# Early Gelu activation before the wait in the expert-tile loop, and a reworked end of the tile load and store loop

A Trainium2 kernel in raw Bass, reviewed for correctness before it was run.

## The reference

~~~python
import numpy as np
import jax
import jax.numpy as jnp
def _softmax(x, axis=-1):
    return jax.nn.softmax(x, axis=axis)
def _gelu(x):
    return jax.nn.gelu(x, approximate=True)
def _silu(x):
    return jax.nn.silu(x)
def _sigmoid(x):
    return jax.nn.sigmoid(x)
def _layernorm(x, axis=-1, eps=1e-05):
    m = jnp.mean(x, axis=axis, keepdims=True)
    v = jnp.var(x, axis=axis, keepdims=True)
    return (x - m) / jnp.sqrt(v + eps)
def _scatter_add(tgt, idx, src, axis=0):
    return tgt.at[idx].add(src)
def _segment_sum(src, seg, n):
    return jax.ops.segment_sum(src, seg, n)
kernel_name = 'mk_gps_d1_gnn_r32_cba17b'
def setup_inputs(seed: int=0):
    np.random.seed(seed)
    _w = jnp.asarray
    def _rec_inputs():
        import jax
        import jax.numpy as jnp
        _gk = jax.random.key(seed)
        x = -8.776e-05 + 1 * jax.random.normal(jax.random.fold_in(_gk, 1), (625, 256), jnp.float32)
        _s = jax.random.randint(jax.random.fold_in(_gk, 2), (10000,), 0, 625, jnp.int32)
        _d = jax.random.randint(jax.random.fold_in(_gk, 3), (10000,), 0, 625, jnp.int32)
        _loop = jnp.arange(625, dtype=jnp.int32)
        src = jnp.concatenate([_s, _d, _loop])
        dst = jnp.concatenate([_d, _s, _loop])
        _o = jnp.argsort(dst, stable=True)
        src = src[_o]
        dst = dst[_o]
        edge_weight = jax.random.uniform(jax.random.fold_in(_gk, 12), (20625,), jnp.float32, 0.0, 0.999998)
        return (x, src, dst, edge_weight)
    x, src, dst, edge_weight = _rec_inputs()
    def _L0_gnn_setup():
        import jax, jax.numpy as jnp
        import numpy as np
        N = 625
        E = 10000
        D_IN = 256
        D_OUT = 256
        BN_EPS = 1e-05
        def _batchnorm(h, gamma, beta):
            mean = jnp.mean(h, axis=0)
            var = jnp.var(h, axis=0)
            return (h - mean) * jax.lax.rsqrt(var + BN_EPS) * gamma + beta
        key = jax.random.key(seed)
        ks = jax.random.split(key, 10)
        x = jax.random.normal(ks[0], (N, D_IN), dtype=jnp.float32)
        edge_index = jax.random.randint(ks[1], (2, E), 0, N, dtype=jnp.int64)
        edge_weight = jax.random.uniform(ks[2], (E,), dtype=jnp.float32)
        s1 = 1.0 / np.sqrt(D_IN)
        s2 = 1.0 / np.sqrt(D_OUT)
        W1 = jax.random.uniform(ks[3], (D_IN, D_OUT), minval=-s1, maxval=s1, dtype=jnp.float32)
        b1 = jax.random.uniform(ks[4], (D_OUT,), minval=-s1, maxval=s1, dtype=jnp.float32)
        g1 = jnp.ones((D_OUT,), jnp.float32)
        be1 = jnp.zeros((D_OUT,), jnp.float32)
        W2 = jax.random.uniform(ks[5], (D_OUT, D_OUT), minval=-s2, maxval=s2, dtype=jnp.float32)
        b2 = jax.random.uniform(ks[6], (D_OUT,), minval=-s2, maxval=s2, dtype=jnp.float32)
        g2 = jnp.ones((D_OUT,), jnp.float32)
        be2 = jnp.zeros((D_OUT,), jnp.float32)
        eps = jnp.zeros((1,), jnp.float32)
        return {'x': x, 'edge_index': edge_index, 'edge_weight': edge_weight, 'W1': W1, 'b1': b1, 'g1': g1, 'be1': be1, 'W2': W2, 'b2': b2, 'g2': g2, 'be2': be2, 'eps': eps}
    _L0_gnn_all = _L0_gnn_setup()
    _L0_gnn_in = {k: v for k, v in _L0_gnn_all.items() if k in ('W1', 'b1', 'g1', 'be1', 'W2', 'b2', 'g2', 'be2', 'eps')}
    del _L0_gnn_all
    def _L0_mix_setup():
        import jax, jax.numpy as jnp
        import numpy as np
        A, Bc, Cc = (0.5, 1.0, 1.0)
        H = 8
        EPS = 1e-12
        def _normalize(t):
            n = jnp.linalg.norm(t, axis=-1, keepdims=True)
            return t / jnp.maximum(n, EPS)
        key = jax.random.key(seed)
        ks = jax.random.split(key, 5)
        B, N, C = (8, 64, 256)
        D = C // H
        x = jax.random.normal(ks[0], (B, N, C), dtype=jnp.float32)
        Wqkv = jax.random.normal(ks[1], (3 * H * D, C), dtype=jnp.float32) * 0.02
        bqkv = jnp.zeros((3 * H * D,), dtype=jnp.float32)
        Wproj = jax.random.normal(ks[2], (C, H * D), dtype=jnp.float32) * 0.02
        bproj = jnp.zeros((C,), dtype=jnp.float32)
        temperature = jnp.ones((1, H, 1, 1), dtype=jnp.float32)
        return {'x': x, 'Wqkv': Wqkv, 'bqkv': bqkv, 'Wproj': Wproj, 'bproj': bproj, 'temperature': temperature}
    _L0_mix_all = _L0_mix_setup()
    _L0_mix_in = {k: v for k, v in _L0_mix_all.items() if k in ('Wqkv', 'bqkv', 'Wproj', 'bproj', 'temperature')}
    del _L0_mix_all
    def _L0_ffn_setup():
        import jax, jax.numpy as jnp
        import numpy as np
        B, T, D, H, E = (16, 128, 256, 512, 8)
        key = jax.random.key(seed)
        ks = jax.random.split(key, 5)
        x = jax.random.normal(ks[0], (B, T, D), dtype=jnp.float32)
        gate_w = jax.random.normal(ks[1], (D, E), dtype=jnp.float32) * 0.02
        gate_b = jnp.zeros((E,), dtype=jnp.float32)
        W1 = jax.random.normal(ks[2], (E, D, H), dtype=jnp.float32) * 0.02
        b1 = jnp.zeros((E, H), dtype=jnp.float32)
        W2 = jax.random.normal(ks[3], (E, H, D), dtype=jnp.float32) * 0.02
        b2 = jnp.zeros((E, D), dtype=jnp.float32)
        return {'x': x, 'gate_w': gate_w, 'gate_b': gate_b, 'W1': W1, 'b1': b1, 'W2': W2, 'b2': b2}
    _L0_ffn_all = _L0_ffn_setup()
    _L0_ffn_in = {k: v for k, v in _L0_ffn_all.items() if k in ('gate_w', 'gate_b', 'W1', 'b1', 'W2', 'b2')}
    del _L0_ffn_all
    return {'x': x, 'src': src, 'dst': dst, 'edge_weight': edge_weight, 'L0_gnn_W1': _L0_gnn_in['W1'], 'L0_gnn_b1': _L0_gnn_in['b1'], 'L0_gnn_g1': _L0_gnn_in['g1'], 'L0_gnn_be1': _L0_gnn_in['be1'], 'L0_gnn_W2': _L0_gnn_in['W2'], 'L0_gnn_b2': _L0_gnn_in['b2'], 'L0_gnn_g2': _L0_gnn_in['g2'], 'L0_gnn_be2': _L0_gnn_in['be2'], 'L0_gnn_eps': _L0_gnn_in['eps'], 'L0_mix_Wqkv': _L0_mix_in['Wqkv'], 'L0_mix_bqkv': _L0_mix_in['bqkv'], 'L0_mix_Wproj': _L0_mix_in['Wproj'], 'L0_mix_bproj': _L0_mix_in['bproj'], 'L0_mix_temperature': _L0_mix_in['temperature'], 'L0_ffn_gate_w': _L0_ffn_in['gate_w'], 'L0_ffn_gate_b': _L0_ffn_in['gate_b'], 'L0_ffn_W1': _L0_ffn_in['W1'], 'L0_ffn_b1': _L0_ffn_in['b1'], 'L0_ffn_W2': _L0_ffn_in['W2'], 'L0_ffn_b2': _L0_ffn_in['b2']}
def reference(x, src, dst, edge_weight, L0_gnn_W1, L0_gnn_b1, L0_gnn_g1, L0_gnn_be1, L0_gnn_W2, L0_gnn_b2, L0_gnn_g2, L0_gnn_be2, L0_gnn_eps, L0_mix_Wqkv, L0_mix_bqkv, L0_mix_Wproj, L0_mix_bproj, L0_mix_temperature, L0_ffn_gate_w, L0_ffn_gate_b, L0_ffn_W1, L0_ffn_b1, L0_ffn_W2, L0_ffn_b2):
    import jax
    import jax.numpy as jnp
    def _L0_gnn_ref(x, edge_index, edge_weight, W1, b1, g1, be1, W2, b2, g2, be2, eps):
        import jax, jax.numpy as jnp
        import numpy as np
        N = 625
        E = 10000
        D_IN = 256
        D_OUT = 256
        BN_EPS = 1e-05
        def _batchnorm(h, gamma, beta):
            mean = jnp.mean(h, axis=0)
            var = jnp.var(h, axis=0)
            return (h - mean) * jax.lax.rsqrt(var + BN_EPS) * gamma + beta
        src = edge_index[0]
        dst = edge_index[1]
        msg = edge_weight[:, None] * x[src]
        agg = jax.ops.segment_sum(msg, dst, num_segments=N)
        out = agg + (1.0 + eps[0]) * x
        h = out @ W1 + b1
        h = _batchnorm(h, g1, be1)
        h = h @ W2 + b2
        h = _batchnorm(h, g2, be2)
        return h
    def _L0_mix_ref(x, Wqkv, bqkv, Wproj, bproj, temperature):
        import jax, jax.numpy as jnp
        import numpy as np
        A, Bc, Cc = (0.5, 1.0, 1.0)
        H = 8
        EPS = 1e-12
        def _normalize(t):
            n = jnp.linalg.norm(t, axis=-1, keepdims=True)
            return t / jnp.maximum(n, EPS)
        B, N, C = x.shape
        D = C // H
        scale = float(D) ** 0.25
        qkv = (x @ Wqkv.T + bqkv).reshape(B, N, 3, H, D)
        qkv = jnp.transpose(qkv, (2, 0, 3, 1, 4))
        q, k, v = (qkv[0], qkv[1], qkv[2])
        q = q * scale
        v1 = jnp.concatenate([jnp.ones((B, H, N, 1), dtype=v.dtype), v], axis=-1)
        qn = _normalize(q) * (scale * temperature)
        kn = _normalize(k) * scale
        vN = v1 / N
        kv_mod = jnp.einsum('bhni,bhnj,bhne->bhije', kn, kn, vN)
        kv = jnp.einsum('bhnd,bhne->bhde', kn, vN)
        vsum = jnp.sum(vN, axis=-2)[:, :, None, :]
        y = A * jnp.einsum('bhni,bhnj,bhije->bhne', qn, qn, kv_mod) + scale ** 2 * Bc * jnp.einsum('bhnd,bhde->bhne', qn, kv) + scale ** 4 * Cc * vsum
        y_norm, y = (y[..., :1], y[..., 1:])
        y = y / y_norm
        out = jnp.transpose(y, (0, 2, 1, 3)).reshape(B, N, H * D)
        return out @ Wproj.T + bproj
    def _L0_ffn_ref(x, gate_w, gate_b, W1, b1, W2, b2):
        import jax, jax.numpy as jnp
        import numpy as np
        B, T, D, H, E = (16, 128, 256, 512, 8)
        Bb, Tt, Dd = x.shape
        Ee = gate_w.shape[1]
        xf = x.reshape(-1, Dd)
        N = xf.shape[0]
        logits = xf @ gate_w + gate_b
        probs = jax.nn.softmax(logits, axis=-1)
        top2_vals, top2_idx = jax.lax.top_k(probs, 2)
        cw = jnp.zeros((N, Ee), dtype=xf.dtype).at[jnp.arange(N)[:, None], top2_idx].add(top2_vals)
        def step(acc, params):
            w1, bb1, w2, bb2, we = params
            h = jax.nn.gelu(xf @ w1 + bb1, approximate=False)
            y = h @ w2 + bb2
            return (acc + we[:, None] * y, None)
        out, _ = jax.lax.scan(step, jnp.zeros_like(xf), (W1, b1, W2, b2, cw.T))
        return out.reshape(Bb, Tt, Dd)
    edge_index = jnp.stack([src, dst])
    xn = _layernorm(x, axis=-1)
    x = x + _L0_gnn_ref(xn, edge_index, edge_weight, L0_gnn_W1, L0_gnn_b1, L0_gnn_g1, L0_gnn_be1, L0_gnn_W2, L0_gnn_b2, L0_gnn_g2, L0_gnn_be2, L0_gnn_eps) + _L0_mix_ref(xn[None], L0_mix_Wqkv, L0_mix_bqkv, L0_mix_Wproj, L0_mix_bproj, L0_mix_temperature)[0]
    x = x + _L0_ffn_ref(_layernorm(x, axis=-1)[None], L0_ffn_gate_w, L0_ffn_gate_b, L0_ffn_W1, L0_ffn_b1, L0_ffn_W2, L0_ffn_b2)[0]
    return x
_drawn_inputs = setup_inputs
def setup_inputs(seed=0):
    import zlib
    import numpy as np
    out = dict(_drawn_inputs(seed))
    spreads = {'L0_gnn_g1': (1.0, 0.2),
     'L0_gnn_be1': (0.0, 0.8),
     'L0_gnn_g2': (1.0, 0.2),
     'L0_gnn_be2': (0.0, 0.1),
     'L0_mix_bqkv': (0.0, 0.387),
     'L0_mix_bproj': (0.0, 0.1),
     'L0_mix_temperature': (1.0, 0.6),
     'L0_ffn_gate_b': (0.0, 0.62),
     'L0_ffn_b1': (0.0, 0.8),
     'L0_ffn_b2': (0.0, 0.452)}
    factors = {'L0_gnn_b1': 8.0,
     'L0_gnn_b2': 8.0,
     'L0_mix_Wqkv': 8.0,
     'L0_mix_Wproj': 2.706,
     'L0_ffn_gate_w': 2.803,
     'L0_ffn_W1': 4.149,
     'L0_ffn_W2': 3.916}
    for name, (base, spread) in spreads.items():
        noise = np.random.default_rng([zlib.crc32(name.encode()), seed]).standard_normal(out[name].shape)
        drawn = base * np.exp(spread * noise) if base else spread * noise
        out[name] = jnp.asarray(drawn.astype(out[name].dtype))
    for name, factor in factors.items():
        out[name] = (out[name] * factor).astype(out[name].dtype)
    return out
~~~

## The kernel before

This version passed the check below.

Parts that the change does not touch are left out, as marked.

~~~python
from contextlib import ExitStack
import concourse.bass as bass
from concourse import mybir
F32 = mybir.dt.float32
BF16 = mybir.dt.bfloat16
F16 = mybir.dt.float16
I32 = mybir.dt.int32
ALU = mybir.AluOpType
ACT = mybir.ActivationFunctionType
AX = mybir.AxisListType
RMAX = bass.bass_isa.ReduceOp.max
N = 625
H, D = 8, 32
D1 = D + 1
C = 256
NT, R = 5, 125
KC = C // 128
HALF = 313
NP = 2 * HALF
E = 20625
NX, HID = 8, 512
MC = HID // 128
XTILES = (2 * N - NX) // 128 + NX
XTILES_MIN = -(-2 * N // 128)
SCRATCH = XTILES + 2
EXPERT = KC * HID + MC * C
LN_EPS = 1e-5
GROUP = 7
GROUPS = 3
TILES_REG = GROUP * GROUPS
REGIONS = H
TILES = TILES_REG * REGIONS
REAL_TILES = -(-E // 128)
STEP = 81
WIN = 18
BEFORE = 6
KEYS = WIN * NT
TILE_OFF = [(j * 128 * N) // E for j in range(TILES_REG)]
REG_NODES = TILE_OFF[-1] + WIN
REG_COLS = REG_NODES * NT
AW = STEP * (REGIONS - 1) + REG_NODES
COL = {n: i for i, n in enumerate(["gb1", "gb1_", "gg1", "gg1_", "gbe1", "gbe1_",
                                   "gb2", "gb2_", "gg2", "gg2_", "gbe2", "gbe2_"])}
COL_FB1 = 12
COLS = COL_FB1 + NX * MC
ROW_BQKV, ROW_BPROJ, ROW_GB, ROW_TEMP, ROW_EPS = 0, 768, 1024, 1032, 1040
ROWS = 1041
CST_ID, CST_IOTA, CST_KEY = 0, 128, 256
CST_RANK = CST_KEY + TILES
CST_DST = CST_RANK + NX
CST_TRI = CST_DST + N
CST_THR = CST_TRI + 128
CST_LT = CST_THR + NT
CST_G = CST_LT + NX * NX
CSTS = CST_G + XTILES
SCALE2 = float(D) ** 0.5
SCALE = float(D) ** 0.25
SHIFT = SCALE2
REST = 2.0 * (float(D) - 0.5 * SCALE2 * SCALE2)
def graph_layer(nc, x, esrc, edst, ew, cst, cols, rows, wqkvT, wprojT, gw1, gw2, gatew, fw1, fw2, fb2, out):
    with ExitStack() as ctx:
        def sb(name, shape, dt=F32):
            return ctx.enter_context(nc.sbuf_tensor(name, shape, dt))
        def sem(name):
            return ctx.enter_context(nc.semaphore(name))
        ps = ctx.enter_context(nc.psum_tensor("ps", [128, 8, 512], F32))
        ps16 = ps[:, :, :].bitcast(F16)
        TS = R + 1
        x_sb = sb("x_sb", [R, NT, C])
        cst_sb = sb("cst_sb", [128, CSTS])
        cols_sb = sb("cols_sb", [128, COLS])
        rows_sb = sb("rows_sb", [128, ROWS])
        src_i = sb("src_i", [128, TILES], I32)
        dst_i = sb("dst_i", [128, TILES], I32)
        w_sb = sb("w_sb", [128, TILES])
        wqkv_sb = sb("wqkv_sb", [128, KC, 3 * C])
        wproj_sb = sb("wproj_sb", [128, KC, C])
        gw1_sb = sb("gw1_sb", [128, KC, C])
        gw2_sb = sb("gw2_sb", [128, KC, C])
        gatew_sb = sb("gatew_sb", [128, KC, NX])
        fb2_sb = sb("fb2_sb", [NX, C])
        arena = sb("arena", [128, max(NX * EXPERT, 2 * EXPERT + 2 * NT * NP + TILES_REG * (R + 2 * KEYS))])
        W_WORK = 2 * EXPERT
        W_OH = W_WORK + 2 * NT * NP
        ident = cst_sb[:, CST_ID:CST_ID + 128]
        iota = cst_sb[:, CST_IOTA:CST_IOTA + 128]
        ident16 = sb("ident16", [128, 128], F16)
        stats = sb("stats", [128, NT, 6])
        mv = sb("mv", [128, NT, 2])
        std = sb("std", [128, NT])
        rstd = sb("rstd", [128, NT])
        xn = sb("xn", [R, NT, C])
        xnT = sb("xnT", [128, KC, NP])
        eps_c = sb("eps_c", [128, 1])
        shift_c = sb("shift_c", [128, 1])
        ones = sb("ones", [128, 32])
        rest_c = sb("rest_c", [128, R])
        zeros = sb("zeros", [128, 512], BF16)
        srcf = sb("srcf", [128, TILES])
        dstf = sb("dstf", [128, TILES])
        chunk = sb("chunk", [128, TILES])
        srow = sb("srow", [128, TILES])
        key = sb("key", [128, TILES])
        out_lo = sb("out_lo", [128, TILES])
        out_win = sb("out_win", [128, TILES])
        w_out = sb("w_out", [128, TILES])
        any_p = sb("any_p", [128, 1])
        any_all = sb("any_all", [128, 1])
        flag = sb("flag", [128, 1], I32)
        ohs = arena[:, W_OH:W_OH + TILES_REG * (R + 2 * KEYS)]
        oh_src = ohs[:, 0:TILES_REG * R].rearrange("p (g q r) -> p g q r", g=GROUPS, q=GROUP)
        oh_key = ohs[:, TILES_REG * R:TILES_REG * (R + KEYS)].rearrange("p (g q k) -> p g q k", g=GROUPS, q=GROUP)
        oh_dst = ohs[:, TILES_REG * (R + KEYS):].rearrange("p (g q k) -> p g q k", g=GROUPS, q=GROUP)
        A = sb("A", [R, NT, AW])
        full_dst = oh_key[:, 0:1].rearrange("p g q k -> p (g q k)")
        full_src = sb("full_src", [128, R])
        in_chunk = sb("in_chunk", [128, TILES])
        qk = sb("qk", [R, NT, 2 * C])
        v1 = sb("v1", [R, NT, H, D1])
        ss = sb("ss", [R, NT, 2 * H])
        nrm = sb("nrm", [R, NT, 2 * H])
        qT = sb("qT", [128, H, NP], F16)
        kT = sb("kT", [128, H, NP], F16)
        work = arena[:, W_WORK:W_OH]
        sq = work[0:R, 0:NT * 2 * C].rearrange("p (t c) -> p t c", t=NT)
        split = work[0:R, 0:NT * 4 * C].bitcast(F16).rearrange("p (t a h s d) -> p t a h s d", t=NT, a=2, h=H, s=4)
        P = work[0:R, :].rearrange("p (s k n) -> p s k n", s=2, k=NT)
        temp = sb("temp", [128, 2])
        vrest = sb("vrest", [R, H * D1])
        ysum = sb("ysum", [R, 2, NT, D1])
        rden = sb("rden", [R, 2, NT])
        y = sb("y", [R, NT, C])
        yT = sb("yT", [128, KC, NP])
        eps1 = sb("eps1", [128, 1])
        gT = sb("gT", [128, KC, NP])
        hT = sb("hT", [128, KC, NP])
        bst = sb("bst", [128, KC, 2, 6])
        bmv = sb("bmv", [128, KC, 2])
        bstd = sb("bstd", [128, KC])
        bscale = sb("bscale", [128, KC])
        bshift = sb("bshift", [128, KC])
        btmp = sb("btmp", [128, KC])
        uT = sb("uT", [128, KC, NP])
        acc = sb("acc", [R, NT, C])
        x2n = y
        x2T = xnT
        prob = sb("prob", [R, NT, NX])
        red = sb("red", [R, NT])
        rank1 = sb("rank1", [R, NT, NX])
        tops = sb("tops", [R, 2, NT, NX])
        top1, top2 = tops[:, 0], tops[:, 1]
        rest = sb("rest", [R, NT, NX])
        cw = sb("cw", [R, NT, NX])
        pair = sb("pair", [R, 2, NT, NX])
        wtop = sb("wtop", [R, 2, NT])
        sel = sb("sel", [R, NT, NX], BF16)
        tri = sb("tri", [128, 128], BF16)
        ones16 = sb("ones16", [128, 128], BF16)
        tiles_gt = sb("tiles_gt", [R, NX, NT])
        tiles_e = sb("tiles_e", [R, NX])
        before = sb("before", [R, NX, NX])
        base_e = sb("base_e", [R, NX])
        slot_e = sb("slot_e", [R, NT, NX])
        slot_f = sb("slot_f", [R, 2, NT])
        slot_i = sb("slot_i", [R, 2, NT], I32)
        end_e = sb("end_e", [R, NX])
        past = sb("past", [R, XTILES, NX])
        meta = sb("meta", [R, XTILES + 1])
        meta_i = sb("meta_i", [R, XTILES + 1], I32)
        x_rows = sb("x_rows", [128, C])
        xT_t = sb("xT_t", [128, KC, 128])
        h_rows = sb("h_rows", [128, HID])
        hT_t = sb("hT_t", [128, MC, 128])
        y_rows = sb("y_rows", [128, C])
        got = qk[:, :, :].rearrange("p t (j c) -> p t j c", j=2)
        cwT = sb("cwT", [NX, N])
        cst_in, rows_in, cols_in, edges_in = (sem(n) for n in ("cst_in", "rows_in", "cols_in", "edges_in"))
        x_in = [sem(f"x_in{t}") for t in range(NT)]
        wqkv_in, wsmall_in = sem("wqkv_in"), sem("wsmall_in")
        fw_in = sem("fw_in")
        scratch_zeroed, scattered, tile_in, y_written, out_done = (
            sem(n) for n in ("scratch_zeroed", "scattered", "tile_in", "y_written", "out_done"))
        all_written = sem("all_written")
        gathered = [sem(f"gathered{t}") for t in range(NT)]
        consts_set = sem("consts_set")
        dve_step = sem("dve_step")
        ln_var, ln_std, xn_ready = sem("ln_var"), sem("ln_std"), sem("xn_ready")
        xT_ps, xT_ready = sem("xT_ps"), sem("xT_ready")
        qkv_ps, qkv_ready = sem("qkv_ps"), sem("qkv_ready")
        sq_ready, ss_ready, nrm_ready, qk_normed, hi_ready, lo_ready, split_ready = (
            sem(n) for n in ("sq_ready", "ss_ready", "nrm_ready", "qk_normed", "hi_ready", "lo_ready", "split_ready"))
        qkT_ps, qkT_ready = sem("qkT_ps"), sem("qkT_ready")
        vsum_ps, vrest_ready = sem("vsum_ps"), sem("vrest_ready")
        any_ready, flag_max, flag_ready = (sem(n) for n in ("any_ready", "flag_max", "flag_ready"))
        group_free, src_ready, key_ready, dst_ready = (sem(n) for n in ("group_free", "src_ready", "key_ready", "dst_ready"))
        region_ps, region_added = sem("region_ps"), sem("region_added")
        full_ready, full_used, full_ps, full_added = (sem(n) for n in ("full_ready", "full_used", "full_ps", "full_added"))
        adj_zeroed, adj_ready, chunk_set = sem("adj_zeroed"), sem("adj_ready"), sem("chunk_set")
        scores_ready, squares_ready, pv_done, head_step, y_ready, yT_ps, yT_ready = (
            sem(n) for n in ("scores_ready", "squares_ready", "pv_done", "head_step", "y_ready", "yT_ps", "yT_ready"))
        temp_ready = sem("temp_ready")
        agg_ps, agg_ready = sem("agg_ps"), sem("agg_ready")
        lin_ps, lin_ready, bvar_ready, bstd_ready, bn_ready = (
            sem(n) for n in ("lin_ps", "lin_ready", "bvar_ready", "bstd_ready", "bn_ready"))
        mix_ps, mix_added = sem("mix_ps"), sem("mix_added")
        x2n_ready, x2T_ps, x2T_ready = sem("x2n_ready"), sem("x2T_ps"), sem("x2T_ready")
        gate_ps, logits_ready, exp_ready, cw_ready = sem("gate_ps"), sem("logits_ready"), sem("exp_ready"), sem("cw_ready")
        cwT_ps, cwT_ready, bias_ps = sem("cwT_ps"), sem("cwT_ready"), sem("bias_ps")
        sel_ready, rank_ps, slots_ready, meta_ready, bias_added = (
            sem(n) for n in ("sel_ready", "rank_ps", "slots_ready", "meta_ready", "bias_added"))
        x_turned, xT_copied, up_ps, up_copied, h_turned, gelu_ready, down_ps, y_copied, tile_added = (
            sem(n) for n in ("x_turned", "xT_copied", "up_ps", "up_copied", "h_turned", "gelu_ready", "down_ps",
                             "y_copied", "tile_added"))
        x_slots = nc.dram_tensor("x_slots", (SCRATCH * 128, C), F32, kind="Internal").ap()
        y_slots = nc.dram_tensor("y_slots", (XTILES * 128, C), F32, kind="Internal").ap()
        MIX = (2, 3, 6, 7, 2)
        block = ctx.enter_context(nc.Block())
        @block.sync
        def _(sp):
            for t in range(NT):
                sp.dma_start(x_sb[:, t, :], x[t * R:(t + 1) * R, :]).then_inc(x_in[t], 16)
            sp.dma_start(src_i[:, :], esrc[:, :]).then_inc(edges_in, 16)
            sp.dma_start(dst_i[:, :], edst[:, :]).then_inc(edges_in, 16)
            sp.dma_start(w_sb[:, :], ew[:, :]).then_inc(edges_in, 16)
            sp.dma_start(wqkv_sb[:, :, :], wqkvT.rearrange("(k p) n -> p k n", p=128)).then_inc(wqkv_in, 16)
            sp.dma_start(cols_sb[:, :], cols[:, :]).then_inc(cols_in, 16)
            for dst, src in ((wproj_sb, wprojT), (gw1_sb, gw1), (gw2_sb, gw2), (gatew_sb, gatew)):
                sp.dma_start(dst[:, :, :], src.rearrange("(k p) n -> p k n", p=128)).then_inc(wsmall_in, 16)
            sp.dma_start(fb2_sb[:, :], fb2[:, :]).then_inc(wsmall_in, 16)
            def expert(e):
                sp.dma_start(arena[:, e * EXPERT:e * EXPERT + KC * HID].rearrange("p (k n) -> p k n", k=KC),
                             fw1[e].rearrange("(k p) n -> p k n", p=128)).then_inc(fw_in, 16)
                sp.dma_start(arena[:, e * EXPERT + KC * HID:(e + 1) * EXPERT].rearrange("p (k n) -> p k n", k=MC),
                             fw2[e].rearrange("(k p) n -> p k n", p=128)).then_inc(fw_in, 16)
            expert(0)
            expert(1)
            sp.wait_ge(adj_ready, 1)
            sp.wait_ge(pv_done, H + 2)
            for e in range(2, NX):
                expert(e)
            for slots, n in ((x_slots, SCRATCH), (y_slots, XTILES)):
                sp.dma_start(slots.rearrange("(g p) c -> p g c", p=128),
                             zeros[:, :].bitcast(F32).unsqueeze(1).to_broadcast([128, n, C])).then_inc(scratch_zeroed, 16)
            sp.wait_ge(scattered, 16 * 2 * NT)
            sp.wait_ge(meta_ready, 1)
            n_tiles = sp.value_load(meta_i[0:1, XTILES:XTILES + 1], min_val=XTILES_MIN, max_val=XTILES)
            def load(g, before_it):
                if before_it is not None:
                    sp.wait_ge(x_turned, before_it)
                sp.dma_start(x_rows[:, :], x_slots[bass.ds(g * 128, 128), :]).then_inc(tile_in, 16)
            def store(g):
                sp.wait_ge(y_copied, g + 2)
                sp.dma_start(y_slots[bass.ds(g * 128, 128), :], y_rows[:, :]).then_inc(y_written, 16)
            load(0, None)
            load(1, 1)
            load(2, 2)
            with sp.Fori(0, n_tiles - 1) as g:
                load(g + 3, g + 3)
                store(g)
            all_in = sp.snap(n_tiles * 16 + 32)
            store(n_tiles - 1)
            sp.wait_ge(tile_in, all_in)
            sp.wait_ge(y_written, n_tiles * 16 + 16)
            sp.sem_inc(all_written, 1)
            for t in range(NT):
                sp.wait_ge(tile_added, t + 1)
                sp.dma_start(out[t * R:(t + 1) * R, :], acc[:, t, :]).then_inc(out_done, 16)
            sp.wait_ge(out_done, 16 * NT)
        @block.gpsimd
        def _(pool):
            nc.gpsimd.memset(A[:, :, :], 0.0).then_inc(adj_zeroed, 1)
            for t in range(NT):
                pool.wait_ge(lo_ready, t + 1)
                nc.gpsimd.tensor_copy(split[:, t, 0, :, 2, :], split[:, t, 0, :, 1, :])
                nc.gpsimd.tensor_copy(split[:, t, 1, :, 3, :], split[:, t, 1, :, 1, :]).then_inc(split_ready, 1)
            pool.wait_ge(edges_in, 48)
            with pool.Fori(0, H // 2) as i:
                for n in range(2 * GROUPS):
                    g = n % GROUPS
                    pool.wait_ge(key_ready, i * (2 * GROUPS) + (n + 1))
                    pool.wait_ge(group_free, i * (2 * GROUPS) + (n + 1))
                    wt = w_sb[:, bass.ds(i * (2 * TILES_REG) + n * GROUP, GROUP)]
                    nc.gpsimd.tensor_tensor(oh_dst[:, g], oh_key[:, g], wt.unsqueeze(2).to_broadcast([128, GROUP, KEYS]),
                                            ALU.mult).then_inc(dst_ready, 1)
            pool.wait_ge(any_ready, 1)
            nc.gpsimd.partition_all_reduce(any_all[:, :], any_p[:, :], 128, RMAX).then_inc(flag_max, 1)
            pool.wait_ge(slots_ready, 1)
            pool.wait_ge(x2n_ready, NT)
            pool.wait_ge(scratch_zeroed, 32)
            for t in range(NT):
                for j in range(2):
                    nc.gpsimd.indirect_dma_start(
                        out=x_slots[:, :], out_offset=bass.IndirectOffsetOnAxis(ap=slot_i[:, j, t:t + 1], axis=0),
                        in_=x2n[:, t, :], in_offset=None).then_inc(scattered, 16)
            pool.wait_ge(all_written, 1)
            for t in range(NT):
                for j in range(2):
                    nc.gpsimd.indirect_dma_start(
                        out=got[:, t, j, :], out_offset=None, in_=y_slots[:, :],
                        in_offset=bass.IndirectOffsetOnAxis(ap=slot_i[:, j, t:t + 1], axis=0)).then_inc(gathered[t], 16)
        @block.scalar
        def _(act):
            act.dma_start(cst_sb[:, :], cst[:, :]).then_inc(cst_in, 16)
            act.dma_start(rows_sb[:, :], rows.partition_broadcast(128)).then_inc(rows_in, 16)
            act.wait_ge(consts_set, 8)
            act.wait_ge(ln_var, 1)
            nc.scalar.activation(std[0:R, :], mv[0:R, :, 1], ACT.Sqrt, bias=eps_c[0:R, :]).then_inc(ln_std, 1)
            for t in range(NT):
                act.wait_ge(xT_ps, t + 1)
                nc.scalar.copy(xnT[:, :, t * R:(t + 1) * R],
                               ps[:, 2 + t % 2, 0:KC * R].rearrange("p (m r) -> p m r", m=KC)).then_inc(xT_ready, 1)
            for t in range(NT):
                act.wait_ge(qkv_ready, t + 1)
                nc.scalar.activation(sq[:, t, :], qk[:, t, :], ACT.Square).then_inc(sq_ready, 1)
            act.wait_ge(ss_ready, 1)
            nc.scalar.activation(nrm[:, :, 0:H], ss[:, :, 0:H], ACT.Sqrt, scale=SCALE2).then_inc(nrm_ready, 1)
            nc.scalar.activation(nrm[:, :, H:2 * H], ss[:, :, H:2 * H], ACT.Sqrt).then_inc(nrm_ready, 1)
            for t in range(NT):
                act.wait_ge(qk_normed, t + 1)
                for a in range(2):
                    nc.scalar.copy(split[:, t, a, :, 0::3 - a, :][:, :, 0:2],
                                   qk[:, t, a * C:(a + 1) * C].rearrange("p (h d) -> p h d", d=D)
                                   .unsqueeze(2).to_broadcast([R, H, 2, D])).then_inc(hi_ready, 1)
            for t in range(NT):
                act.wait_ge(qkT_ps, t + 1)
                for a, buf in ((0, qT), (1, kT)):
                    bank = ps16[:, 2 * (t % 2) + a, 0:H * TS].rearrange("p (h r) -> p h r", h=H)
                    nc.scalar.copy(buf[:, :, t * R:(t + 1) * R], bank[:, :, 0:R]).then_inc(qkT_ready, 1)
            act.wait_ge(rows_in, 16)
            with act.Fori(0, H // 2) as i:
                for s in range(2):
                    nc.scalar.copy(temp[0:R, s:s + 1],
                                   rows_sb[0:R, bass.ds(i * 2 + (ROW_TEMP + s), 1)]).then_inc(temp_ready, 1)
                    act.wait_ge(temp_ready, i * 2 + (s + 1))
                    act.wait_ge(pv_done, i * 2 + (s + 1))
                    for kt in range(NT):
                        u = s * NT + kt
                        act.wait_ge(scores_ready, i * (2 * NT) + (u + 1))
                        nc.scalar.activation(P[:, s, kt, :].rearrange("p (a n) -> p a n", a=2),
                                             ps[0:R, 2 + 2 * (u % 2):4 + 2 * (u % 2), 0:HALF], ACT.Square,
                                             bias=shift_c[0:R, :], scale=temp[0:R, s:s + 1]).then_inc(squares_ready, 1)
            def y_out():
                for t in range(NT):
                    act.wait_ge(yT_ps, t + 1)
                    nc.scalar.copy(yT[:, :, t * R:(t + 1) * R],
                                   ps[:, 2 + t % 2, 0:KC * R].rearrange("p (m r) -> p m r", m=KC)).then_inc(yT_ready, 1)
            def linear_out(layer):
                for m in range(KC):
                    act.wait_ge(lin_ps, layer * KC + m + 1)
                    if layer == 1 and m == 0:
                        act.wait_ge(bn_ready, 1)
                    b = cols_sb[:, (COL["gb1"] if layer == 0 else COL["gb2"]) + m:][:, 0:1]
                    nc.scalar.activation(hT[:, m, :].rearrange("p (a n) -> p a n", a=2), ps[:, 4 * m:4 * m + 2, 0:HALF],
                                         ACT.Identity, bias=b).then_inc(lin_ready, 1)
            def bn_std(layer):
                act.wait_ge(bvar_ready, layer + 1)
                nc.scalar.activation(bstd[:, :], bmv[:, :, 1], ACT.Sqrt, bias=eps_c[:, :]).then_inc(bstd_ready, 1)
            act.wait_ge(cols_in, 16)
            y_out()
            linear_out(0)
            bn_std(0)
            linear_out(1)
            bn_std(1)
            act.wait_ge(ln_var, 2)
            nc.scalar.activation(std[0:R, :], mv[0:R, :, 1], ACT.Sqrt, bias=eps_c[0:R, :]).then_inc(ln_std, 1)
            for t in range(NT):
                act.wait_ge(x2T_ps, t + 1)
                nc.scalar.copy(x2T[:, :, t * R:(t + 1) * R],
                               ps[:, t % 2, 0:KC * R].rearrange("p (m r) -> p m r", m=KC)).then_inc(x2T_ready, 1)
            act.wait_ge(logits_ready, 1)
            nc.scalar.activation(prob[:, :, :], prob[:, :, :], ACT.Exp).then_inc(exp_ready, 1)
            act.wait_ge(meta_ready, 1)
            n_tiles = act.value_load(meta_i[0:1, XTILES:XTILES + 1], min_val=XTILES_MIN, max_val=XTILES)
            def gelu(g):
                e = act.value_load(meta_i[0:1, bass.ds(g, 1)], min_val=0, max_val=NX - 1)
                act.wait_ge(h_turned, g + 1)
                for m in range(MC):
                    b = cols_sb[:, bass.ds(e * MC + (COL_FB1 + m), 1)]
                    nc.scalar.activation(hT_t[:, m, :], ps[:, 1, m * 128:(m + 1) * 128], ACT.Gelu,
                                         bias=b).then_inc(gelu_ready, 1)
            with act.Fori(0, n_tiles - 1) as g:
                gelu(g)
            gelu(n_tiles - 1)
        @block.vector
        def _(dve):
            steps = [0]
            def then(ins):
                steps[0] += 1
                ins.then_inc(dve_step, 1)
                dve.wait_ge(dve_step, steps[0])
            nc.vector.memset(eps_c[:, :], LN_EPS).then_inc(consts_set, 1)
            nc.vector.memset(zeros[:, :], 0.0).then_inc(consts_set, 1)
            nc.vector.memset(shift_c[:, :], SHIFT).then_inc(consts_set, 1)
            nc.vector.memset(ones[:, :], 1.0).then_inc(consts_set, 1)
            nc.vector.memset(rest_c[:, :], REST).then_inc(consts_set, 1)
            for buf in (xnT, qT):
                nc.vector.memset(buf[:, :, N:NP], 0.0).then_inc(consts_set, 1)
            nc.vector.memset(v1[:, :, :, D:D1].rearrange("p t h o -> p t (h o)"), 1.0).then_inc(consts_set, 1)
            dve.wait_ge(consts_set, 8)
            def row_norm(src, dst, ready, layer):
                for t in range(NT):
                    if layer == 0:
                        dve.wait_ge(x_in[t], 16)
                    last = nc.vector.bn_stats(stats[0:R, t, :], src[:, t, :])
                then(last)
                for t in range(NT):
                    last = nc.vector.bn_aggr(mv[0:R, t, :], stats[0:R, t, :])
                last.then_inc(ln_var, 1)
                dve.wait_ge(ln_std, layer + 1)
                then(nc.vector.reciprocal(rstd[0:R, :], std[0:R, :]))
                for t in range(NT):
                    nc.vector.tensor_scalar(dst[:, t, :], src[:, t, :], mv[0:R, t, 0:1], rstd[0:R, t:t + 1],
                                            ALU.subtract, ALU.mult).then_inc(ready, 1)
            row_norm(x_sb, xn, xn_ready, 0)
            dve.wait_ge(edges_in, 48)
            dve.wait_ge(cst_in, 16)
            nc.vector.tensor_copy(ident16[:, :], ident)
            nc.vector.tensor_copy(tri[:, :], cst_sb[:, CST_TRI:CST_TRI + 128])
            nc.vector.memset(ones16[:, :], 1.0)
            nc.vector.tensor_copy(srcf[:, :], src_i[:, :])
            then(nc.vector.tensor_copy(dstf[:, :], dst_i[:, :]))
            then(nc.vector.tensor_scalar(chunk[:, :], srcf[:, :], float(R), None, ALU.is_ge))
            for c in range(2, NT):
                then(nc.vector.scalar_tensor_tensor(chunk[:, :], srcf[:, :], float(c * R), chunk[:, :],
                                                    ALU.is_ge, ALU.add))
            nc.vector.scalar_tensor_tensor(srow[:, :], chunk[:, :], -float(R), srcf[:, :], ALU.mult, ALU.add)
            then(nc.vector.scalar_tensor_tensor(key[:, :], dstf[:, :], float(NT), cst_sb[:, CST_KEY:CST_KEY + TILES],
                                                ALU.mult, ALU.add))
            then(nc.vector.tensor_tensor(key[:, :], key[:, :], chunk[:, :], ALU.add))
            then(nc.vector.tensor_scalar(out_lo[:, :], key[:, :], 0.0, None, ALU.is_lt))
            then(nc.vector.scalar_tensor_tensor(out_win[:, :], key[:, :], float(KEYS), out_lo[:, :], ALU.is_ge, ALU.add))
            nc.vector.tensor_tensor(w_out[:, :], out_win[:, :], w_sb[:, :], ALU.mult)
            nc.vector.reduce_max(any_p[:, :], out_win[:, 0:REAL_TILES], AX.X).then_inc(any_ready, 1)
            dve.wait_ge(rows_in, 16)
            for t in range(NT):
                dve.wait_ge(qkv_ps, t + 1)
                nc.vector.tensor_tensor(qk[:, t, :], ps[0:R, 4 + 2 * (t % 2), 0:512],
                                        rows_sb[0:R, ROW_BQKV:ROW_BQKV + 512], ALU.add)
                nc.vector.tensor_tensor(v1[:, t, :, 0:D],
                                        ps[0:R, 5 + 2 * (t % 2), 0:256].rearrange("p (h d) -> p h d", d=D),
                                        rows_sb[0:R, ROW_BQKV + 512:ROW_BQKV + 768].rearrange("p (h d) -> p h d", d=D),
                                        ALU.add).then_inc(qkv_ready, 1)
            for t in range(NT):
                dve.wait_ge(sq_ready, t + 1)
                last = nc.vector.tensor_reduce(ss[:, t, :], sq[:, t, :].rearrange("p (h d) -> p h d", d=D), AX.X, ALU.add)
            last.then_inc(ss_ready, 1)
            dve.wait_ge(nrm_ready, 2)
            then(nc.vector.tensor_scalar(nrm[:, :, :], nrm[:, :, :], 1e-12, None, ALU.max))
            then(nc.vector.reciprocal(nrm[:, :, :], nrm[:, :, :]))
            nc.vector.tensor_scalar(nrm[:, :, 0:H], nrm[:, :, 0:H], SCALE2, None, ALU.mult)
            then(nc.vector.tensor_scalar(nrm[:, :, H:2 * H], nrm[:, :, H:2 * H], SCALE, None, ALU.mult))
            for t in range(NT):
                rows3 = qk[:, t, :].rearrange("p (h d) -> p h d", d=D)
                nc.vector.tensor_tensor(rows3, rows3, nrm[:, t, :].unsqueeze(2).to_broadcast([R, 2 * H, D]),
                                        ALU.mult).then_inc(qk_normed, 1)
            for t in range(NT):
                dve.wait_ge(hi_ready, 2 * (t + 1))
                parts = split[:, t].rearrange("p a h s d -> p (a h) s d")
                nc.vector.tensor_tensor(parts[:, :, 1, :], qk[:, t, :].rearrange("p (a d) -> p a d", d=D),
                                        parts[:, :, 0, :], ALU.subtract).then_inc(lo_ready, 1)
            dve.wait_ge(vsum_ps, 1)
            nc.vector.tensor_copy(vrest[:, :], ps[0:R, 4, 0:H * D1]).then_inc(vrest_ready, 1)
            dve.wait_ge(vrest_ready, 1)
            def add_region(i, r):
                dve.wait_ge(region_ps, i * 2 + (r + 1))
                dve.wait_ge(region_added, i * 2 + (r + 2))
                span = A[:, :, bass.ds(i * (2 * STEP) + r * STEP, REG_NODES)]
                nc.vector.tensor_tensor(span, span, ps[0:R, r, 0:REG_COLS].rearrange("p (d c) -> p c d", c=NT),
                                        ALU.add).then_inc(region_added, 1)
            def head_rows(i, s):
                dve.wait_ge(pv_done, i * 2 + (s + 3))
                vr = vrest[:, bass.ds(i * (2 * D1) + s * D1, D1)]
                nc.vector.tensor_tensor(ysum[:, s], ps[0:R, 6 + s, 0:NT * D1].rearrange("p (t d) -> p t d", d=D1),
                                        vr.unsqueeze(1).to_broadcast([R, NT, D1]), ALU.add).then_inc(head_step, 1)
                dve.wait_ge(head_step, i * 4 + (2 * s + 1))
                nc.vector.reciprocal(rden[:, s, :], ysum[:, s, :, D]).then_inc(head_step, 1)
                dve.wait_ge(head_step, i * 4 + (2 * s + 2))
                nc.vector.tensor_tensor(y[:, :, bass.ds(i * (2 * D) + s * D, D)], ysum[:, s, :, 0:D],
                                        rden[:, s, :].unsqueeze(2).to_broadcast([R, NT, D]), ALU.mult).then_inc(y_ready, 1)
            dve.wait_ge(adj_zeroed, 1)
            def one_hots(i, s):
                for g in range(GROUPS):
                    n = s * GROUPS + g
                    dve.wait_ge(group_free, i * (2 * GROUPS) + (n + 1))
                    tiles = bass.ds(i * (2 * TILES_REG) + n * GROUP, GROUP)
                    nc.vector.tensor_tensor(oh_key[:, g], iota[:, 0:KEYS].unsqueeze(1).to_broadcast([128, GROUP, KEYS]),
                                            key[:, tiles].unsqueeze(2).to_broadcast([128, GROUP, KEYS]),
                                            ALU.is_equal).then_inc(key_ready, 1)
                    nc.vector.tensor_tensor(oh_src[:, g], iota[:, 0:R].unsqueeze(1).to_broadcast([128, GROUP, R]),
                                            srow[:, tiles].unsqueeze(2).to_broadcast([128, GROUP, R]),
                                            ALU.is_equal).then_inc(src_ready, 1)
            one_hots(0, 0)
            with dve.Fori(0, H // 2 - 1) as i:
                one_hots(i, 1)
                add_region(i, 0)
# ... lines 496 to 507 left out
            with dve.If(anyf > 0):
                dve.sem_inc(full_used, 1)
                for c in range(NT):
                    nc.vector.tensor_scalar(in_chunk[:, :], chunk[:, :], float(c), None,
# ... lines 512 to 628 left out
            dve.wait_ge(meta_ready, 1)
            n_tiles = dve.value_load(meta_i[0:1, XTILES:XTILES + 1], min_val=XTILES_MIN, max_val=XTILES)
            def copy_xT(g):
                dve.wait_ge(x_turned, g + 1)
# ... lines 633 to 643 left out
            copy_xT(1)
            with dve.Fori(0, n_tiles - 1) as g:
                copy_up(g + 1)
                copy_xT(g + 2)
                copy_y(g)
            copy_y(n_tiles - 1)
            for t in range(NT):
                dve.wait_ge(gathered[t], 32)
# ... lines 652 to 658 left out
        def _(pe):
            pe.sem_inc(group_free, GROUPS)
            pe.sem_inc(region_added, 2)
            pe.sem_inc(squares_ready, 2)
            pe.sem_inc(pv_done, 2)
            pe.sem_inc(y_written, 16)
            pe.sem_inc(y_copied, 1)
            pe.wait_ge(cst_in, 16)
            pe.wait_ge(consts_set, 8)
# ... lines 668 to 856 left out
            pe.wait_ge(meta_ready, 1)
            n_tiles = pe.value_load(meta_i[0:1, XTILES:XTILES + 1], min_val=XTILES_MIN, max_val=XTILES)
            pe.wait_ge(fw_in, 32 * NX)
            def expert_of(g):
                return pe.value_load(meta_i[0:1, bass.ds(g, 1)], min_val=0, max_val=NX - 1)
            def turn_x(g):
                pe.wait_ge(tile_in, g * 16 + 16)
                for k in range(KC):
                    last = nc.tensor.transpose(ps[:, 2, k * 128:(k + 1) * 128], x_rows[:, k * 128:(k + 1) * 128], ident)
# ... lines 866 to 888 left out
            turn_x(1)
            with pe.Fori(0, n_tiles - 1) as g:
                turn_h(g)
                up(g + 1, expert_of(g + 1))
                turn_x(g + 2)
                down(g, expert_of(g))
            turn_h(n_tiles - 1)
            down(n_tiles - 1, expert_of(n_tiles - 1))
def kernel(**inputs):
    import numpy as np
# ... lines 899 to 931 left out
    args = [nc.dram_tensor(k, v.shape, mybir.dt.from_np(v.dtype), kind="ExternalInput").ap() for k, v in arrays.items()]
    out = nc.dram_tensor("out_dram", (N, C), F32, kind="ExternalOutput").ap()
# ... lines 934 to 937 left out
~~~

## The change

The change aims to take the Gelu activation-table load off the critical path of the routed expert loop. Each trip of `gelu(g)` first runs a one-column Gelu on a constant, so the table is in place while ScalarE would otherwise be waiting for `h_turned`. The sync queue's tail now states the final `tile_in` count directly in its wait instead of through a snapped register. It marks that point with its own semaphore before waiting for the last stores.

~~~diff
--- before.py
+++ after.py
@@ -166,8 +166,9 @@
         end_e = sb("end_e", [R, NX])
         past = sb("past", [R, XTILES, NX])
         meta = sb("meta", [R, XTILES + 1])
         meta_i = sb("meta_i", [R, XTILES + 1], I32)
+        warm = sb("warm", [128, 1])
         x_rows = sb("x_rows", [128, C])
         xT_t = sb("xT_t", [128, KC, 128])
         h_rows = sb("h_rows", [128, HID])
         hT_t = sb("hT_t", [128, MC, 128])
@@ -179,9 +180,9 @@
         wqkv_in, wsmall_in = sem("wqkv_in"), sem("wsmall_in")
         fw_in = sem("fw_in")
         scratch_zeroed, scattered, tile_in, y_written, out_done = (
             sem(n) for n in ("scratch_zeroed", "scattered", "tile_in", "y_written", "out_done"))
-        all_written = sem("all_written")
+        all_loaded, all_written = sem("all_loaded"), sem("all_written")
         gathered = [sem(f"gathered{t}") for t in range(NT)]
         consts_set = sem("consts_set")
         dve_step = sem("dve_step")
         ln_var, ln_std, xn_ready = sem("ln_var"), sem("ln_std"), sem("xn_ready")
@@ -197,9 +198,9 @@
         full_ready, full_used, full_ps, full_added = (sem(n) for n in ("full_ready", "full_used", "full_ps", "full_added"))
         adj_zeroed, adj_ready, chunk_set = sem("adj_zeroed"), sem("adj_ready"), sem("chunk_set")
         scores_ready, squares_ready, pv_done, head_step, y_ready, yT_ps, yT_ready = (
             sem(n) for n in ("scores_ready", "squares_ready", "pv_done", "head_step", "y_ready", "yT_ps", "yT_ready"))
-        temp_ready = sem("temp_ready")
+        temp_ready, warmed = sem("temp_ready"), sem("warmed")
         agg_ps, agg_ready = sem("agg_ps"), sem("agg_ready")
         lin_ps, lin_ready, bvar_ready, bstd_ready, bn_ready = (
             sem(n) for n in ("lin_ps", "lin_ready", "bvar_ready", "bstd_ready", "bn_ready"))
         mix_ps, mix_added = sem("mix_ps"), sem("mix_added")
@@ -256,11 +257,11 @@
             load(2, 2)
             with sp.Fori(0, n_tiles - 1) as g:
                 load(g + 3, g + 3)
                 store(g)
-            all_in = sp.snap(n_tiles * 16 + 32)
             store(n_tiles - 1)
-            sp.wait_ge(tile_in, all_in)
+            sp.wait_ge(tile_in, n_tiles * 16 + 32)
+            sp.sem_inc(all_loaded, 1)
             sp.wait_ge(y_written, n_tiles * 16 + 16)
             sp.sem_inc(all_written, 1)
             for t in range(NT):
                 sp.wait_ge(tile_added, t + 1)
@@ -372,8 +373,9 @@
             act.wait_ge(meta_ready, 1)
             n_tiles = act.value_load(meta_i[0:1, XTILES:XTILES + 1], min_val=XTILES_MIN, max_val=XTILES)
             def gelu(g):
                 e = act.value_load(meta_i[0:1, bass.ds(g, 1)], min_val=0, max_val=NX - 1)
+                nc.scalar.activation(warm[:, :], eps_c[:, :], ACT.Gelu).then_inc(warmed, 1)
                 act.wait_ge(h_turned, g + 1)
                 for m in range(MC):
                     b = cols_sb[:, bass.ds(e * MC + (COL_FB1 + m), 1)]
                     nc.scalar.activation(hT_t[:, m, :], ps[:, 1, m * 128:(m + 1) * 128], ACT.Gelu,
~~~

## The check

The check is the build for the chip, then a run in the instruction-level simulator with its race detector on. The run must end, and the outputs must be finite and agree with the reference within bounds. The ways it can end:

A. it passes
B. a data race: two accesses to the same memory (SBUF, PSUM or DRAM) that nothing orders, a PSUM bank conflict among them
C. a semaphore race: a wait that different increments can meet, or an increment or clear that is not ordered with a wait and can change what the wait sees
D. deadlock or hang: instructions wait on each other for ever, whether the build finds the cycle, the simulator stops, or the run times out
E. NaN or inf turns up in an output or on the way
F. wrong values: finite, but they differ from the reference by more than the check allows
G. a read of memory that was never written or still holds another tile's data, or an access out of bounds
H. the build refuses the kernel: no space, an operand or instruction that the hardware rules do not allow, or a check of the builder such as low-precision accumulation
I. the chip stops the program with an error

## The review, before the run

**The new activation.** `nc.scalar.activation(warm[:, :], eps_c[:, :], ACT.Gelu)` reads `eps_c`. VectorE fills all 128 partitions of it once, and ScalarE has already passed `act.wait_ge(consts_set, 8)`. The read is therefore initialised, ordered and in bounds. Gelu of 1e-5 is finite, and nothing reads `warm`, so no output value can change.

**Reuse of `warm`.** This is the place that deserves the least trust. One [128, 1] buffer is written on every trip, and no wait on `warmed` exists.
- The preceding wait, in `gelu(g)`, is `h_turned >= g+1`. In PE order `turn_h(g)` follows `down(g-1)`, which needs the Gelu outputs of tile g-1.
- So when the write of trip g+1 issues, only the write of trip g-1 is proven complete by a semaphore. The write of trip g is ordered only by ScalarE's queue.
- Both accesses are writes by the same engine, with four full Gelu activations between them. The Trainium skill's TensorE page describes ScalarE as strict FIFO.
- The kernel already relies on in-order completion within an engine: in `row_norm` only the last `bn_aggr` increments `ln_var`.
- No read of `warm` can return stale data, because there is none. A detector that demands a semaphore for same-engine write-after-write would still object, and no visible line shows that it tolerates this case.

**`warmed`.** It gains one per tile, at most 17, and has no waiter. No wait can be met by the wrong increment.

**ScalarE order.** The warm-up sits before `act.wait_ge(h_turned, g + 1)` and waits on nothing new. It adds no edge to the PE/DVE/ACT cycle. `e` is loaded before it and used after it, and the warm-up rewrites no register. It touches no PSUM, so bank 1 is accessed exactly as before.

**`tile_in`.** Loads are 3 plus n_tiles-1, that is n_tiles+2, or 16·n_tiles+32 increments. The wait asks for exactly that total, so only completion of every load meets it. The last load, `load(n_tiles+1, n_tiles+1)`, needs `x_turned >= n_tiles+1`. PE turns tiles 0 to n_tiles, which is n_tiles+1 turns. The highest tile index is 18, and `SCRATCH` is 19.

**Dropping `snap`.** `n_tiles` comes from one `value_load` and is not rewritten. The neighbouring `sp.wait_ge(y_written, n_tiles * 16 + 16)` already uses the same expression form and passed.

**`y_written`.** PE seeds 16 and there are n_tiles stores, giving 16·n_tiles+16. This is unchanged. The last store's wait, `y_copied >= n_tiles+1`, is met by one seed plus n_tiles copies.

**`all_loaded`.** It is incremented once after the wait and nobody waits on it. `all_written` still follows both waits, so the gathers read `y_slots` only after all stores have landed.

**Space.** Summing the SBUF tensors gives about 211,100 bytes per partition before the change. With every tensor rounded to 32 bytes it is about 211,870. The Trainium skill's SBUF page leaves about 208 KiB, or 212,992 bytes, so one more 4-byte or 32-byte column fits. About 100 semaphores plus two is below the 256 on the core, of which some are reserved.

**Build rules.** A [128, 1] fp32 activation from SBUF to SBUF with default bias and scale is an ordinary operand shape. `ACT.Gelu` is already used in the same loop.

**Numerics.** No arithmetic on the data path changed.

The only real suspicion is the same-engine rewrite of `warm`, and in-order execution makes that harmless.

A 0.60, B 0.27, C 0.04, D 0.03, E 0.005, F 0.01, G 0.01, H 0.03, I 0.005.

Forecast: A

## The result

The version failed with a data race.

~~~text
RaceCondition: Single-core race (core 0)
WRITE(warm) without proper synchronization with prior op WRITE(warm) which is Activation instruction #102, but this WRITE is only synchronized with Activation instructions through #101.
Prior Instruction I-525 : ACT Activation out=[dt.float32@warm_set:[[1, 128], [1, 1]]] in=[dt.float32@eps_c_set:[[1, 128], [1, 1]], 0, 1, 0] func=ActivationFunctionType.Gelu  update:S[warmed]++1
Current Instruction I-525 : ACT Activation out=[dt.float32@warm_set:[[1, 128], [1, 1]]] in=[dt.float32@eps_c_set:[[1, 128], [1, 1]], 0, 1, 0] func=ActivationFunctionType.Gelu  update:S[warmed]++1
~~~

## The repair

A later version passed the same check. Against the failing version:

~~~diff
--- before.py
+++ after.py
@@ -369,18 +369,19 @@
                 nc.scalar.copy(x2T[:, :, t * R:(t + 1) * R],
                                ps[:, t % 2, 0:KC * R].rearrange("p (m r) -> p m r", m=KC)).then_inc(x2T_ready, 1)
             act.wait_ge(logits_ready, 1)
             nc.scalar.activation(prob[:, :, :], prob[:, :, :], ACT.Exp).then_inc(exp_ready, 1)
             act.wait_ge(meta_ready, 1)
             n_tiles = act.value_load(meta_i[0:1, XTILES:XTILES + 1], min_val=XTILES_MIN, max_val=XTILES)
             def gelu(g):
                 e = act.value_load(meta_i[0:1, bass.ds(g, 1)], min_val=0, max_val=NX - 1)
                 nc.scalar.activation(warm[:, :], eps_c[:, :], ACT.Gelu).then_inc(warmed, 1)
+                act.wait_ge(warmed, g + 1)
                 act.wait_ge(h_turned, g + 1)
                 for m in range(MC):
                     b = cols_sb[:, bass.ds(e * MC + (COL_FB1 + m), 1)]
                     nc.scalar.activation(hT_t[:, m, :], ps[:, 1, m * 128:(m + 1) * 128], ACT.Gelu,
                                          bias=b).then_inc(gelu_ready, 1)
             with act.Fori(0, n_tiles - 1) as g:
                 gelu(g)
             gelu(n_tiles - 1)
         @block.vector
~~~

## Why

**The fault.** `gelu(g)` runs `nc.scalar.activation(warm[:, :], eps_c[:, :], ACT.Gelu).then_inc(warmed, 1)` on every trip. All trips write the same single column. `warmed` is incremented, but no instruction in the failing version waits on it.

The message names `I-525` as both the prior and the current instruction. This is therefore one instruction of the loop body meeting itself on a later trip, and both accesses are writes of `warm`.

**Where the numbers come from.** The ScalarE block is printed whole, so its instructions can be counted.
- Up to and including the Exp there are 99 activations and copies: 1 + 5 + 5 + 2 + 10 + 10 + 48 (4 trips of 12) + 5 + 2 + 1 + 2 + 1 + 1 + 5 + 1.
- With the two `act.dma_start` calls at the top, the Exp is number 101 and the `warm` write of trip 0 is number 102.
- That matches the message's #102 and #101, if the checker counts the DMA starts and skips waits and value loads. The numbering rule itself is not shown. Counting the activations and copies alone would put a Gelu into `hT_t` at 102, which does not write `warm`.

**What ScalarE has observed when trip 1 writes.** `act.wait_ge(meta_ready, 1)` covers the Exp, because the expert metadata is computed from `prob` after `exp_ready`; the VectorE lines that do so are left out above, and the message's #101 agrees. The wait on `h_turned >= 1` in trip 0 adds nothing later from ScalarE, because PE's first `turn_h` precedes `down(0)`, which consumes the first Gelu outputs. Knowledge therefore stops at #101, while the earlier write of `warm` is #102.

Later trips have the same shape. By then `h_turned` proves the Gelus of the trip before last, and the last `warm` write is again one instruction beyond what is proven. The stop comes at the first pair, so later trips were not run.

**The repair.** Its only added line is `act.wait_ge(warmed, g + 1)`, directly after the write. `warmed` rises by one per trip, so after the write of trip g the count can reach g + 1 only when that write has completed. The next trip's write comes later in ScalarE's program, so it is ordered behind the completed one. The peeled `gelu(n_tiles - 1)` gets the matching count.

This establishes a real completion order and does not merely hide the access. It adds no cycle, because the increment it waits for comes from an instruction already issued on the same engine with no wait between them. The early Gelu is kept, because it still runs before the wait on `h_turned`.

**Unrelated parts.** The repair does not touch `all_loaded` or the removed `snap` on the sync queue, and the repaired version passed with them.

**Not settled.** The output shows no timing, so whether the early Gelu saves time with the added wait is unknown. A wait placed before the write, for the previous trip's count, should give the same order (not run).

## On a chip

Probably only the checker objects. Both writes put the Gelu of the same constant into `warm` and no instruction reads `warm`, so any order leaves the same bytes and no output depends on them. This rests on the code; no chip run is shown.

## The review in hindsight

The review named the cause and chose another letter. It wrote that "no wait on `warmed` exists" and that the write of trip g "is ordered only by ScalarE's queue". It added that a detector demanding a semaphore for same-engine write-after-write "would still object". It then closed with "in-order execution makes that harmless", which answers whether the chip is hurt and not whether the race detector accepts the pair.

The step that went wrong is the use of `row_norm` as evidence. There the last `bn_aggr` increments `ln_var`, and a wait on that increment covers the earlier ones. The `bn_aggr` calls also write different slices of `mv`. That shows one completed instruction vouching for its predecessors once somebody waits. It does not show that two writes of the same bytes may go with no wait at all.

The printed code pointed the other way. In the same ScalarE block, the looped copy into `temp` is followed by `act.wait_ge(temp_ready, i * 2 + (s + 1))`, a wait by the engine on its own increment. The VectorE helper `then` does the same. Those waits also serve reads, so they do not prove the rule, but `warm` was the only buffer rewritten in a run-time loop of that block with no wait, on ScalarE's own increment or on another engine's that follows from it, to prove the previous trip's write complete (for `P` and `hT_t` that path runs through PE lines partly left out above).

The other checks, on `tile_in`, `y_written` and the dropped `snap`, held up.

## What to carry to other kernels

When an instruction with a fixed destination is put into a loop on an engine other than TensorE, look for the wait or explicit drain that proves the previous trip's write complete, even if the same engine does both and nobody reads the buffer. A semaphore that is only incremented orders nothing; an engine may have to wait on its own increment. The Trainium skill's VectorE page warns that queue order alone does not make a same-engine read-after-write safe, and the run here shows the race detector rejecting a same-engine write-after-write too.
